# A change to a kernel

A Trainium2 kernel in Tile for eight cores. Each change is traced through the code before it is run; then its result is given, and at the end why.

## The inputs

From the reference program:

~~~python
kernel_name = 'mk_sandwich_d1_jaxref_r8_67650f'
_drawn_inputs = setup_float32
def setup_float32(seed: int=0):
    np.random.seed(seed)
    _w = jnp.asarray
    def _L0_attn_setup():
        import jax, jax.numpy as jnp
        import numpy as np
        B, T, C = (4, 512, 256)
        key = jax.random.key(0)
        k0, k1, k2, k3 = jax.random.split(key, 4)
        s = 0.02
        x = jax.random.normal(k0, (B, T, C), jnp.float32)
        W_act = jax.random.normal(k1, (C, 2 * C), jnp.float32) * s
        W_val = jax.random.normal(k2, (C, C), jnp.float32) * s
        W_rec = jax.random.normal(k3, (C, 2 * C), jnp.float32) * s
        return {'x': x, 'W_act': W_act, 'W_val': W_val, 'W_rec': W_rec}
    _L0_attn_in = _L0_attn_setup()
    def _L0_ffn_setup():
        import jax, jax.numpy as jnp
        import numpy as np
        B, S, H = (2, 64, 256)
        E, I, K = (64, 176, 6)
        NS = 2
        SH_I = I * NS
        key = jax.random.key(0)
        ks = jax.random.split(key, 6)
        s = 0.02
        return {'hidden_states': jax.random.normal(ks[0], (B, S, H), jnp.float32), 'gate_w': jax.random.normal(ks[1], (E, H), jnp.float32) * s, 'experts_w1': jax.random.normal(ks[2], (E, I, H), jnp.float32) * s, 'experts_w2': jax.random.normal(ks[3], (E, H, I), jnp.float32) * s, 'shared_gate_up': jax.random.normal(ks[4], (2 * SH_I, H), jnp.float32) * s, 'shared_down': jax.random.normal(ks[5], (H, SH_I), jnp.float32) * s}
    _L0_ffn_in = _L0_ffn_setup()
    _d = {'L0_attn_x': _L0_attn_in['x'], 'L0_attn_W_act': _L0_attn_in['W_act'], 'L0_attn_W_val': _L0_attn_in['W_val'], 'L0_attn_W_rec': _L0_attn_in['W_rec'], 'L0_ffn_gate_w': _L0_ffn_in['gate_w'], 'L0_ffn_experts_w1': _L0_ffn_in['experts_w1'], 'L0_ffn_experts_w2': _L0_ffn_in['experts_w2'], 'L0_ffn_shared_gate_up': _L0_ffn_in['shared_gate_up'], 'L0_ffn_shared_down': _L0_ffn_in['shared_down']}
    _x0 = _d['L0_attn_x']
    _d['L0_attn_x'] = jax.random.normal(jax.random.fold_in(jax.random.key(0), 1), (2, 512, 256), dtype=_x0.dtype)
    del _x0
    return _d
def setup_float32(seed=0):
    import zlib
    import numpy as np
    out = dict(_drawn_inputs(seed))
    spreads = {}
    factors = {}
    for name, (base, spread) in spreads.items():
        noise = np.random.default_rng([zlib.crc32(name.encode()), seed]).standard_normal(out[name].shape)
        drawn = base * np.exp(spread * noise) if base else spread * noise
        out[name] = jnp.asarray(drawn.astype(out[name].dtype))
    for name, factor in factors.items():
        out[name] = (out[name] * factor).astype(out[name].dtype)
    return out
def setup_inputs():
    return {k: jnp.asarray(v).astype(jnp.bfloat16) for k, v in setup_float32(0).items()}
~~~

## The kernel

This version passes the check below.

~~~python
import math
import numpy as np
import concourse.bass as bass
from concourse import mybir
BF = mybir.dt.bfloat16
F32 = mybir.dt.float32
OP = mybir.AluOpType
AF = mybir.ActivationFunctionType
ALL = [list(range(8))]
EPS = 1e-5
MAGIC = 12582912.0
NCH = 2
TC = 512 // NCH
OW = TC // 4
MT = TC // 128
NB = 8 * OW
KC = 11
def input_shard_spec():
    every = ("core_a", "core_b", "hbm")
    return {
        "L0_attn_x": ("core_a", None, None),
        "L0_ffn_experts_w1": (every, None, None),
        "L0_ffn_experts_w2": (every, None, None),
    }
def kernel(tc, ins, outs):
    nc = tc.nc
    x_d = ins["L0_attn_x"]
    wa_d, wv_d, wr_d = ins["L0_attn_W_act"], ins["L0_attn_W_val"], ins["L0_attn_W_rec"]
    gw_d = ins["L0_ffn_gate_w"]
    w1_d, w2_d = ins["L0_ffn_experts_w1"], ins["L0_ffn_experts_w2"]
    sg_d, sd_d = ins["L0_ffn_shared_gate_up"], ins["L0_ffn_shared_down"]
    out_d = outs[0]
    V, S, P, T, Y = nc.vector, nc.scalar, nc.gpsimd, nc.tensor, nc.sync
    table, act = S.preload_act_table_set, S.activation
    with (
        tc.sbuf_pool(name="w", bufs=1) as W,
        tc.sbuf_pool(name="a", bufs=1) as A,
        tc.sbuf_pool(name="st", bufs=1) as ST,
        tc.sbuf_pool(name="hs", bufs=11) as HS,
        tc.sbuf_pool(name="hc", bufs=11) as HC,
        tc.psum_pool(name="mm", bufs=4) as PM,
        tc.psum_pool(name="acc", bufs=1) as PA,
        tc.psum_pool(name="fr", bufs=1) as PF,
    ):
        x2g = [[A.tile([128, 8, OW], BF, name=f"x2g{c}{h}") for h in range(2)] for c in range(NCH)]
        cg = [A.tile([8, 8, OW], BF, name=f"cg{c}") for c in range(NCH)]
        rb = [[A.tile([128, 8, 2, OW], BF, name="rb0")]]
        rb.append([A.tile([128, 8, OW], BF, name=f"rb1{hh}") for hh in range(2)])
        og = [A.tile([OW, 8, 256], BF, name=f"og{c}") for c in range(NCH)]
        with tc.collective(
            replica_groups=ALL,
            shared_outs=[t[:] for t in x2g[0] + x2g[1] + cg + rb[0] + rb[1] + og],
            sems=4 * NCH + 2,
        ) as cc:
            with tc.manual_schedule():
                body(tc, nc, V, S, P, T, Y, W, A, ST, HS, HC, PM, PA, PF, cc, x2g, cg, rb, og,
                     x_d, wa_d, wv_d, wr_d, gw_d, w1_d, w2_d, sg_d, sd_d, out_d, act, table)
def body(tc, nc, V, S, P, T, Y, W, A, ST, HS, HC, PM, PA, PF, cc, x2g, cg, rb, og,
         x_d, wa_d, wv_d, wr_d, gw_d, w1_d, w2_d, sg_d, sd_d, out_d, act, table):
    uid = [0]
    def small(n):
        uid[0] += 1
        return ST.tile([128, n], F32, name=f"t{uid[0]}")
    xt = W.tile([128, 4, 256], BF, name="xt")
    xv = x_d.rearrange("o (q p) c -> p (o q) c", p=128)
    for c in range(NCH):
        Y.dma_start(out=xt[:, c * MT : c * MT + MT, :], in_=xv[:, c * MT : c * MT + MT, :])
    wa = W.tile([128, 2, 512], BF, name="wa")
    S.dma_start(out=wa[:], in_=wa_d.rearrange("(j two) k -> j two k", two=2))
    w1 = W.tile([128, KC, 256], BF, name="w1")
    w1v = w1_d.rearrange("e (j k) h -> (e j) k h", k=KC)
    Y.dma_start(out=w1[:, 0:6], in_=w1v[:, 0:6])
    wr = W.tile([128, 2, 512], BF, name="wr")
    Y.dma_start(out=wr[:], in_=wr_d.rearrange("(o p) k -> p o k", p=128))
    Y.dma_start(out=w1[:, 6:KC], in_=w1v[:, 6:KC])
    wv = W.tile([128, 2, 256], BF, name="wv")
    Y.dma_start(out=wv[:], in_=wv_d.rearrange("(o p) k -> p o k", p=128))
    cst_np = np.zeros((128, 2, OW), np.float32)
    turns = ((np.arange(OW) + 1) % 8) / 8.0
    cst_np[:, 0, :] = turns + 0.25
    cst_np[:, 1, :] = turns
    cst_d = nc.inline_tensor(cst_np.reshape(128, 2 * OW), name="phase_turns")
    cst = W.tile([128, 2, OW], F32, name="cst")
    Y.dma_start(out=cst[:].rearrange("p a b -> p (a b)"), in_=cst_d[:, :])
    gw = W.tile([64, 256], BF, name="gw")
    Y.dma_start(out=gw[:], in_=gw_d[:, :])
    w2 = W.tile([128, 2, 8, 176], BF, name="w2")
    for two in range(2):
        Y.dma_start(out=w2[:, two], in_=w2_d.rearrange("e (p two) i -> p two e i", two=2)[:, two])
    sg = W.tile([88, 2, 4, 256], BF, name="sg")
    Y.dma_start(out=sg[:], in_=sg_d.rearrange("(two p k) h -> p two k h", two=2, k=4))
    sd = W.tile([128, 2, 352], BF, name="sd")
    Y.dma_start(out=sd[:], in_=sd_d.rearrange("(o p) i -> p o i", p=128))
    idb = W.tile([128, 128], BF, name="idb")
    wz = W.tile([128, 512], BF, name="wz")
    V.memset(idb[:], 1.0)
    P.affine_select(
        out=idb[:], in_=idb[:], pattern=[[-1, 128]], compare_op=OP.is_equal,
        fill=0.0, base=0, channel_multiplier=1,
    )
    V.memset(wz[:], 0.0)
    table("natural_log_exp_and_others")
    pid_s = S.partition_id()
    pid_v = V.partition_id()
    pid_p = P.partition_id()
    tdst = W.tile([1, 16], BF, name="tdst")
    V.tensor_copy(tdst[:, 0:4], wz[0:1, bass.ds((pid_v % 4) * 2, 4)])
    S.copy(tdst[:, 4:8], wz[0:1, bass.ds((pid_s % 4) * 2, 4)])
    idf = W.tile([128, 128], F32, name="idf")
    V.memset(idf[:], 1.0)
    epst = W.tile([128, 1], F32, name="epst")
    V.memset(epst[:], EPS)
    mhalf = W.tile([128, 4], F32, name="mhalf")
    V.memset(mhalf[:], -0.5)
    xnT = A.tile([128, 2, 513], BF, name="xnT")
    V.memset(xnT[:, :, 0:1], 0.0)
    zer = W.tile([128, TC], F32, name="zer")
    V.memset(zer[:], 0.0)
    xo = A.tile([OW, NCH, 256], BF, name="xo")
    for c in range(NCH):
        P.dma_start(
            out=xo[:, c, :],
            in_=x_d[:, bass.ds((pid_p % 4) * OW + c * TC, OW), :].rearrange("o t c -> (o t) c"),
        )
    P.affine_select(
        out=idf[:], in_=idf[:], pattern=[[-1, 128]], compare_op=OP.is_equal,
        fill=0.0, base=0, channel_multiplier=1,
    )
    ind = W.tile([8, 8, 16], BF, name="ind")
    P.tensor_copy(ind[:], idb[0:8, 0:8].unsqueeze(2).broadcast_to([8, 8, 16]))
    def front(c, dt=F32):
        t = PF.tile([128, 512], F32, name=f"f{c}")
        return t[:] if dt == F32 else t[:].bitcast(dt)
    def mm(dt=F32):
        t = PM.tile([128, 512], F32, name="mm")
        return t[:] if dt == F32 else t[:].bitcast(dt)
    def warm(n, ps, w=512):
        for _ in range(n):
            T.matmul(ps[:, 0:w], wz[:, 0:128], wz[:, 0:w], start=True, stop=True)
    def hold(groups, ps):
        col, evacs = 0, []
        for jobs, dst in groups:
            c0, m = col, jobs[0].shape[1]
            for j in jobs:
                k = j.shape[0]
                T.transpose(ps[0:m, col : col + k], j, idb[0:k, 0:k])
                col += k
            src = ps[0:m, c0:col].rearrange("p (a b) -> p a b", b=dst.shape[2])
            evacs.append((dst, src))
        def done(eng):
            for dst, src in evacs:
                (V.tensor_copy if eng == "v" else S.copy)(dst, src)
        return done
    def transposes(jobs, dst, evac, bank=None):
        ps = mm(BF) if bank is None else front(bank, BF)
        col = 0
        for j in jobs:
            k, m = j.shape[0], j.shape[1]
            T.transpose(ps[0:m, col : col + k], j, idb[0:k, 0:k])
            col += k
        m = jobs[0].shape[1]
        src = ps[0:m, 0:col]
        if len(dst.shape) == 3:
            src = src.rearrange("p (a b) -> p a b", b=dst.shape[2])
        if evac is None:
            return lambda eng: (V.tensor_copy if eng == "v" else S.copy)(dst, src)
        if evac == "v":
            V.tensor_copy(dst, src)
        else:
            S.copy(dst, src)
    waT = W.tile([128, 2, 4, 128], BF, name="waT")
    wrT = W.tile([128, 4, 256], BF, name="wrT")
    wvT = W.tile([128, 2, 256], BF, name="wvT")
    gT = W.tile([128, 2, 64], F32, name="gT")
    w1T = W.tile([128, KC, 2, 128], BF, name="w1T")
    w2T = W.tile([128, KC, 2, 128], BF, name="w2T")
    sgT = W.tile([128, 2, 2, 4, 88], BF, name="sgT")
    sdT = W.tile([88, 4, 256], BF, name="sdT")
    def wr_jobs(kh):
        return (
            [wr[:, o, kc * 128 : kc * 128 + 128] for kc in (2 * kh, 2 * kh + 1) for o in range(2)],
            wrT[:, 2 * kh : 2 * kh + 2, :],
        )
    def f_wr(kh, ev):
        transposes(*wr_jobs(kh), ev)
    def f_wv(ev):
        return transposes([wv[:, o, ri::2] for ri in range(2) for o in range(2)], wvT[:], ev)
    def f_gw(ev):
        return transposes([gw[:, h * 128 : h * 128 + 128] for h in range(2)], gT[:], ev)
    def f_w1(n, ev):
        k0, k1 = 2 * n, min(KC, 2 * n + 2)
        return transposes(
            [w1[:, k, h * 128 : h * 128 + 128] for k in range(k0, k1) for h in range(2)],
            w1T[:, k0:k1].rearrange("p k h m -> p (k h) m"), ev,
        )
    def w2_jobs(k0, k1):
        return (
            [w2[:, two].rearrange("p e i -> p (e i)")[:, k::KC] for k in range(k0, k1) for two in range(2)],
            w2T[:, k0:k1].rearrange("p k h m -> p (k h) m"),
        )
    def f_w2(n, ev):
        return transposes(*w2_jobs(2 * n, 2 * n + 2), ev)
    def h_w2(k0, k1, bank):
        return hold([w2_jobs(k0, k1)], PA.tile([128, 512], F32, name=f"acc{bank}")[:].bitcast(BF))
    def h_sg(h):
        return hold(
            [([sg[:, gu, k, h * 128 : h * 128 + 128] for gu in range(2) for k in range(4)],
              sgT[:, h].rearrange("p g k m -> p (g k) m"))],
            mm(BF),
        )
    def h_sd():
        return hold(
            [([sd[:, o, k::4] for k in range(4) for o in range(2)],
              sdT[:].rearrange("p k (o m) -> p (k o) m", o=2))],
            mm(BF),
        )
    def var_eps(mv, n, rows):
        ve = small(n)
        V.tensor_scalar(ve[0:rows], mv[0:rows, :, 1], EPS, None, OP.add)
        return ve
    def rstd(ve, n, rows):
        rs = small(n)
        P.tensor_tensor(rs[0:rows], ve[0:rows], mhalf[0:rows, 0:n], OP.pow)
        return rs
    class Chunk:
        pass
    C = [Chunk() for _ in range(NCH)]
    for i, o in enumerate(C):
        o.c = i
    def ln_bn(o, which=range(MT)):
        if 0 in which:
            o.bs = small(MT * 6)[:].rearrange("p (n s) -> p n s", n=MT)
        for n in which:
            V.bn_stats(o.bs[:, n, :], xt[:, o.c * MT + n, :])
    def ln_rs(o):
        o.mv = small(MT * 2)[:].rearrange("p (n s) -> p n s", n=MT)
        for n in range(MT):
            V.bn_aggr(o.mv[:, n, :], o.bs[:, n, :])
        lv, o.rs = small(MT), small(MT)
        act(lv[:], o.mv[:, :, 1], AF.Ln, bias=epst[:])
        act(o.rs[:], lv[:], AF.Exp, scale=-0.5)
    xn = A.tile([128, 4, 256], BF, name="xn")
    def ln_xn(o, which=range(MT)):
        for n in which:
            i = o.c * MT + n
            V.tensor_scalar(
                xn[:, i, :], xt[:, i, :], o.mv[:, n, 0:1], o.rs[:, n : n + 1], OP.subtract, OP.mult
            )
    def ln_T(o):
        t0 = o.c * TC
        ps = front(o.c, BF)
        for h in range(2):
            for n in range(MT):
                i = o.c * MT + n
                T.transpose(
                    ps[:, h * TC + n * 128 : h * TC + n * 128 + 128],
                    xn[:, i, h * 128 : h * 128 + 128], idb[:],
                )
        o.xps = ps
        if o.c == 0:
            ln_Te(o)
    def ln_Te(o):
        t0 = o.c * TC
        V.tensor_copy(
            xnT[:, :, 1 + t0 : 1 + t0 + TC], o.xps[:, 0 : 2 * TC].rearrange("p (h t) -> p h t", h=2)
        )
        o.xoT = A.tile([128, 2, OW + 1], BF, name=f"xoT{o.c}")
        P.tensor_copy(o.xoT[:], xnT[:, :, bass.ds((pid_p % 4) * OW + t0, OW + 1)])
    def gate_mm(o):
        o.kp = front(o.c)
        for ri in range(2):
            for i, kc in enumerate((2, 3, 0, 1)):
                off = o.c * TC + (1 if kc >= 2 else 0)
                T.matmul(
                    o.kp[:, ri * TC : ri * TC + TC], waT[:, ri, kc, :], xnT[:, kc % 2, off : off + TC],
                    start=i == 0, stop=i == 3,
                )
    def new(o, name, shape, dt=F32):
        if getattr(o, name, None) is None:
            setattr(o, name, A.tile(shape, dt, name=f"{name}{o.c}"))
        return getattr(o, name)
    def g_relu(o):
        act(new(o, "kr", [128, 2, TC])[:].rearrange("p a t -> p (a t)"), o.kp[:, 0 : 2 * TC], AF.Relu)
    full = slice(0, TC)
    H0, H1 = slice(0, TC // 2), slice(TC // 2, TC)
    def g_exp(o, s=full):
        e = new(o, "e", [128, 2, TC])
        if hasattr(o, "kr"):
            src, o.em = o.kr[:], e
        else:
            src = o.kp[:, 0 : 2 * TC].rearrange("p (a t) -> p a t", a=2)
        act(e[:, :, s], src[:, :, s], AF.Exp, scale=-1.0)
    def g_min(o, s=full):
        V.tensor_scalar(new(o, "em", [128, 2, TC])[:, :, s], o.e[:, :, s], 1.0, None, OP.min)
    def g_ln(o, s=full):
        act(new(o, "lg", [128, 2, TC])[:, :, s], o.em[:, :, s], AF.Ln, bias=1.0)
    def g_w(o):
        P.tensor_tensor(new(o, "w", [128, TC])[:], o.lg[:, 0], o.lg[:, 1], OP.subtract)
    def g_sq(o, s=full):
        act(new(o, "sq", [128, 2, TC])[:, :, s], o.lg[:, :, s], AF.Exp, scale=-2.0)
    def g_q(o, s=full):
        V.tensor_tensor(new(o, "q", [128, TC])[:, s], o.sq[:, 0, s], o.sq[:, 1, s], OP.add)
    def g_L(o, s=full):
        act(new(o, "L", [128, TC])[:, s], o.q[:, s], AF.Ln)
    def carry(o, name, s, init):
        if s.start:
            return getattr(o, name)[:, s.start - 1 : s.start]
        return init if o.c == 0 else getattr(C[o.c - 1], name)[:, TC - 1 : TC]
    def g_M(o, s=full):
        m = new(o, "M", [128, TC])
        V.tensor_tensor_scan(m[:, s], o.L[:, s], o.L[:, s], carry(o, "M", s, -1e30), OP.max, OP.max)
    def g_SL(o, s=full):
        sl = new(o, "SL", [128, TC])
        V.tensor_tensor_scan(sl[:, s], o.L[:, s], o.M[:, s], carry(o, "SL", s, 0.0), OP.add, OP.subtract)
    def g_u(o):
        act(new(o, "u", [128, TC])[:], o.w[:], AF.Tanh, scale=0.5)
    def g_th(o):
        act(new(o, "th", [128, TC])[:], o.u[:], AF.Arctan)
    def g_TH(o):
        init = 0.0 if o.c == 0 else C[o.c - 1].TH[:, TC - 1 : TC]
        V.tensor_tensor_scan(new(o, "TH", [128, TC])[:], o.th[:], zer[:], init, OP.add, OP.add)
    def r_mm(o):
        o.rp = front(o.c)
        for i, kc in enumerate((2, 3, 0, 1)):
            off = 1 if kc >= 2 else 0
            T.matmul(
                o.rp[0:OW, 0:256], o.xoT[:, kc % 2, off : off + OW], wrT[:, kc, :],
                start=i == 0, stop=i == 3,
            )
    def r_sig(o):
        act(new(o, "rg", [OW, 256])[:], o.rp[0:OW, 0:256], AF.Sigmoid)
    def r_pow(o):
        P.tensor_tensor(new(o, "r2", [OW, 256])[:], o.rg[:], o.rg[:], OP.mult)
        P.tensor_tensor(new(o, "r4", [OW, 256])[:], o.r2[:], o.r2[:], OP.mult)
    def p_sn(o):
        own = bass.ds((pid_s % 4) * OW, OW)
        act(new(o, "sn", [128, OW])[:], o.SL[:, own], AF.Sigmoid, scale=-0.5)
    def p_sp(o):
        own = bass.ds((pid_s % 4) * OW, OW)
        act(new(o, "sp", [128, OW])[:], o.SL[:, own], AF.Sigmoid, scale=0.5)
    def p_rn(o):
        V.reciprocal(new(o, "rn", [128, OW])[:], o.sn[:])
    def p_mag(o):
        V.tensor_tensor(new(o, "Pm", [128, OW])[:], o.rn[:], o.sp[:], OP.mult)
    def p_ph(o):
        own = bass.ds((pid_v % 4) * OW, OW)
        V.scalar_tensor_tensor(
            new(o, "ph", [128, 2, OW])[:], o.TH[:, own].unsqueeze(1).broadcast_to([128, 2, OW]),
            1.0 / (2 * math.pi), cst[:], OP.mult, OP.add,
        )
    def p_nr(o):
        V.tensor_scalar(new(o, "nr", [128, 2, OW])[:], o.ph[:], MAGIC, MAGIC, OP.add, OP.subtract)
    def p_fr(o):
        V.tensor_tensor(new(o, "fr", [128, 2, OW])[:], o.ph[:], o.nr[:], OP.subtract)
    def p_sin(o):
        act(new(o, "cs", [128, 2, OW])[:], o.fr[:], AF.Sin, scale=6.283185)
    def v_mm(o):
        kv = new(o, "kv", [128, 2, OW], BF)
        V.tensor_tensor(kv[:], o.cs[:], o.Pm[:].unsqueeze(1).broadcast_to([128, 2, OW]), OP.mult)
        o.vp = front(o.c)
        for ri in range(2):
            T.matmul(o.vp[0:OW, 0:256], kv[:, ri, :], wvT[:, ri, :], start=ri == 0, stop=ri == 1)
    def a_at(o):
        V.scalar_tensor_tensor(
            new(o, "at", [OW, 256])[:], o.r4[:], 0.0625, o.vp[0:OW, 0:256], OP.max, OP.mult
        )
    def a_bn(o):
        o.abs = small(6)
        V.bn_stats(o.abs[0:OW], o.at[:])
    def a_ag(o):
        o.mv1 = small(2)[:].rearrange("p (n s) -> p n s", n=1)
        V.bn_aggr(o.mv1[0:OW, 0, :], o.abs[0:OW])
    def a_rs(o):
        o.rs1 = rstd(var_eps(o.mv1, 1, OW), 1, OW)
    def a_stats(o):
        a_at(o)
        a_bn(o)
        a_ag(o)
        a_rs(o)
    def xo_bn(o):
        o.xbs, o.xmv = small(6), small(2)
        V.bn_stats(o.xbs[0:OW], xo[:, o.c, :])
    def xo_ag(o):
        V.bn_aggr(o.xmv[0:OW], o.xbs[0:OW])
    def xo_sm(o):
        o.mxo, o.vxo, o.m2 = o.xmv[0:OW, 0:1], small(1)[0:OW], small(1)[0:OW]
        V.tensor_scalar(o.vxo, o.xmv[0:OW, 1:2], EPS, None, OP.add)
        V.tensor_scalar(o.m2, o.xmv[0:OW, 0:1], -2.0, None, OP.mult)
    def x_dot(o):
        dot = o.dot = small(1)[0:OW]
        V.scalar_tensor_tensor(
            new(o, "ax", [OW, 256])[:], o.at[:], 2.0 / 256.0, xo[:, o.c, :], OP.mult, OP.mult, accum_out=dot
        )
    def x_cov(o):
        o.cov = small(1)[0:OW]
        V.scalar_tensor_tensor(o.cov, o.mv1[0:OW, 0, 0:1], o.m2, o.dot, OP.mult, OP.add)
    def x_var(o):
        s1, s2 = small(1)[0:OW], small(1)[0:OW]
        rs1 = o.rs1[0:OW, 0:1]
        V.scalar_tensor_tensor(s1, o.mv1[0:OW, 0, 1:2], rs1, o.cov, OP.mult, OP.add)
        o.mx = small(1)
        V.scalar_tensor_tensor(o.mx[0:OW], o.mv1[0:OW, 0, 0:1], rs1, o.mxo, OP.mult, OP.add)
        V.scalar_tensor_tensor(s2, s1, rs1, o.vxo, OP.mult, OP.add)
        o.rs2 = small(1)
        P.tensor_tensor(o.rs2[0:OW], s2, mhalf[0:OW, 0:1], OP.pow)
    def x_sum(o):
        V.scalar_tensor_tensor(
            new(o, "xp1", [OW, 256])[:], o.at[:], o.rs1[0:OW, 0:1], xo[:, o.c, :], OP.mult, OP.add
        )
    def x_norm(o):
        V.tensor_scalar(
            new(o, "x2", [OW, 256])[:], o.xp1[:], o.mx[0:OW, 0:1], o.rs2[0:OW, 0:1],
            OP.subtract, OP.mult,
        )
    def x_T(o):
        o.xp = [front(o.c), mm()] if o.c == 0 else [front(o.c)] * 2
        o.xc = [0, 0] if o.c == 0 else [0, OW]
        for h in range(2):
            c = o.xc[h]
            T.transpose(o.xp[h][:, c : c + OW], o.x2[:, h * 128 : h * 128 + 128], idf[0:OW, 0:OW])
    def x_send(o):
        c = o.c
        x2b = new(o, "x2b", [128, 2, OW], BF)
        sems = [cc.sems[4 * c], cc.sems[4 * NCH + 1] if c == 0 else cc.sems[4 * c]]
        total = 0
        for h in range(2):
            if c == 0:
                V.tensor_copy(x2b[:, h, :], o.xp[h][:, 0:OW])
            elif h == 0:
                S.copy(x2b[:].rearrange("p a b -> p (a b)"), o.xp[0][:, 0 : 2 * OW])
            inc = cc.remote_dma_broadcast_einops(
                x2g[c][h][:], x2b[:, h, :], remote_sem=sems[h], repeat="R p f -> S p R f"
            )
            total += inc
            if c == 0:
                cc.wait_inc(sems[h], inc, acquire=[x2g[c][h][:]])
        if c:
            cc.wait_inc(sems[0], total, acquire=[t[:] for t in x2g[c]])
    def x_f32(o):
        x2f = new(o, "x2f", [128, 2, OW])
        if o.c:
            S.copy(x2f[:].rearrange("p a b -> p (a b)"), o.xp[0][:, 0 : 2 * OW])
        else:
            for h in range(2):
                V.tensor_copy(x2f[:, h, :], o.xp[h][:, 0:OW])
    def x_res(o):
        mr = small(1)
        V.tensor_tensor(mr[0:OW], o.mv1[0:OW, 0, 0:1], o.rs1[0:OW, 0:1], OP.mult)
        P.tensor_scalar(new(o, "x1", [OW, 256])[:], o.xp1[:], mr[0:OW, 0:1], None, OP.subtract)
    def t_mm(o):
        o.lp = front(o.c)
        for h in range(2):
            T.matmul(o.lp[0:OW, 0:64], o.x2f[:, h, :], gT[:, h, :], start=h == 0, stop=h == 1)
    def t_max(o):
        o.t8, o.nm = small(8), small(1)
        V.max(o.t8[0:OW], o.lp[0:OW, 0:64])
        V.tensor_scalar(o.nm[0:OW], o.t8[0:OW, 0:1], -0.5, None, OP.mult)
        V.tensor_scalar(new(o, "ms", [OW, 64])[:], o.lp[0:OW, 0:64], o.t8[0:OW, 5:6], None, OP.is_ge)
    def t_tanh(o):
        act(new(o, "tt", [OW, 64])[:], o.lp[0:OW, 0:64], AF.Tanh, bias=o.nm[0:OW], scale=0.5)
    def t_soft1(o):
        V.tensor_scalar(new(o, "dn", [OW, 64])[:], o.tt[:], -1.0, 1.0, OP.mult, OP.add)
        V.reciprocal(new(o, "rc", [OW, 64])[:], o.dn[:])
    def t_soft2(o):
        V.scalar_tensor_tensor(new(o, "ex", [OW, 64])[:], o.tt[:], 1.0, o.rc[:], OP.add, OP.mult)
    def t_soft3(o):
        o.den = small(1)
        V.scalar_tensor_tensor(
            new(o, "cw", [OW, 64])[:], o.ms[:], 1.0, o.ex[:], OP.mult, OP.mult, accum_out=o.den[0:OW]
        )
    def t_soft4(o):
        o.rd = small(1)
        V.reciprocal(o.rd[0:OW], o.den[0:OW])
    def t_soft5(o):
        V.tensor_scalar(new(o, "cb", [OW, 64], BF)[:], o.cw[:], o.rd[0:OW, 0:1], None, OP.mult)
    def t_send(o):
        c = o.c
        cT = new(o, "cT", [64, OW], BF)
        transposes([o.cb[:]], cT[:], "v", c)
        inc = cc.remote_dma_broadcast_einops(
            cg[c][:], cT[:], remote_sem=cc.sems[4 * c + 1], rearrange="R (S a) f -> S a R f"
        )
        cc.wait_inc(cc.sems[4 * c + 1], inc, acquire=[cg[c][:]])
    def s_up(o):
        s_mm(o)
        s_fin(o)
    def s_mm(o):
        gup = o.gup = mm()
        for gu in range(2):
            for k in range(4):
                for h in range(2):
                    T.matmul(
                        gup[0:88, (gu * 4 + k) * OW : (gu * 4 + k) * OW + OW], sgT[:, h, gu, k, :],
                        o.x2b[:, h, :], start=h == 0, stop=h == 1,
                    )
    def s_fin(o):
        gup = o.gup
        act(new(o, "sgs", [88, 4 * OW], BF)[:], gup[0:88, 0 : 4 * OW], AF.Silu)
        V.tensor_tensor(new(o, "su", [88, 4 * OW], BF)[:], gup[0:88, 4 * OW : 8 * OW], o.sgs[:], OP.mult)
    def e_uh(o, k, h):
        if h == 0:
            o.hp[k] = mm()
            o.hs[k] = HS.tile([128, 512], BF, name="hs")
        T.matmul(
            o.hp[k], w1T[:, k, h, :], x2g[o.c][h][:].rearrange("p r t -> p (r t)"),
            start=h == 0, stop=h == 1,
        )
    def e_up(o, k):
        for h in range(2):
            e_uh(o, k, h)
    def e_silu(o, k):
        act(o.hs[k][:], o.hp[k], AF.Silu)
    def up(o, k):
        e_up(o, k)
        e_silu(o, k)
    def e_cx(o):
        o.cp = mm()
        T.matmul(
            o.cp, ind[:].rearrange("e a b -> e (a b)"), cg[o.c][:].rearrange("e r t -> e (r t)"),
            start=True, stop=True,
        )
    def e_cxs(o):
        S.copy(new(o, "cx", [128, NB], BF)[:], o.cp)
    def e_cxd(o):
        Y.dma_start(
            out=new(o, "cx", [128, NB], BF)[:],
            in_=cg[o.c][:].rearrange("e r t -> e (r t)").unsqueeze(1).broadcast_to([8, 16, NB]),
        )
    def e_mul(o, k):
        hc = HC.tile([128, 512], BF, name="hc")
        V.tensor_tensor(hc[:], o.hs[k][:], o.cx[:], OP.mult)
        o.hc[k] = hc
    def e_dn(o, k, hh):
        if k == 0:
            o.acc[hh] = PA.tile([128, 512], F32, name=f"acc{hh}")
        T.matmul(o.acc[hh][:], w2T[:, k, hh, :], o.hc[k][:], start=k == 0, stop=k == KC - 1)
    def send_half(o, hh):
        sem = cc.sems[4 * o.c + 2 if hh == 0 else 4 * NCH]
        dst, ob = rb[o.c][hh], o.ob[hh]
        inc = cc.remote_dma_broadcast_einops(dst[:], ob[:], remote_sem=sem, rearrange="R P S F -> S P R F")
        cc.wait_inc(sem, inc, acquire=[dst[:]])
    def e_half(o):
        o.ob = [new(o, f"ob{hh}", [128, 8, OW], BF) for hh in range(2)]
        V.tensor_copy(o.ob[0][:], o.acc[0][:].rearrange("p (r t) -> p r t", r=8))
        send_half(o, 0)
    def e_dq(o, k, q):
        if k == 0:
            o.aq[q] = PA.tile([128, 512], F32, name="acc1") if q == 0 else PM.tile([128, 512], F32, name="mm")
        T.matmul(
            o.aq[q][:, 0:256], w2T[:, k, 1, :], o.hc[k][:, q * 256 : q * 256 + 256],
            start=k == 0, stop=k == KC - 1,
        )
    def e_quarter(o, q):
        src = o.aq[q][:, 0:256].rearrange("p (r t) -> p r t", r=4)
        S.copy(o.ob[1][:, 4 * q : 4 * q + 4], src)
        if q:
            send_half(o, 1)
    def e_down(o, k):
        if k == 0:
            o.ops = [PA.tile([128, 512], F32, name=f"acc{hh}") for hh in range(2)]
        for hh in range(2):
            T.matmul(o.ops[hh][:], w2T[:, k, hh, :], o.hc[k][:], start=k == 0, stop=k == KC - 1)
    def e_send(o):
        c = o.c
        ob = new(o, "ob", [128, 8, 2, OW], BF)
        src = [p[:].rearrange("p (r t) -> p r t", r=8) for p in o.ops]
        V.tensor_copy(ob[:, :, 0, :], src[0])
        S.copy(ob[:, :, 1, :], src[1])
        inc = cc.remote_dma_broadcast_einops(
            rb[c][0][:].rearrange("p r a b -> p r (a b)"), ob[:].rearrange("p r a b -> p r (a b)"),
            remote_sem=cc.sems[4 * c + 2], rearrange="R P S F -> S P R F",
        )
        cc.wait_inc(cc.sems[4 * c + 2], inc, acquire=[rb[c][0][:]])
    def z_sh(o):
        o.fp = front(o.c)
        for k in range(4):
            T.matmul(
                o.fp[0:OW, 0:256], o.su[:, k * OW : k * OW + OW], sdT[:, k, :],
                start=k == 0, stop=False, skip_group_check=True,
            )
    def z_sum(o):
        r = rb[o.c][0][:].rearrange("p r a b -> p r (a b)")
        s4 = new(o, "s4", [128, 4, 2 * OW])
        P.tensor_tensor(s4[:], r[:, 0:4], r[:, 4:8], OP.add)
        s2 = new(o, "s2", [128, 2, 2 * OW])
        P.tensor_tensor(s2[:], s4[:, 0:2], s4[:, 2:4], OP.add)
        s1 = new(o, "s1", [128, 2, OW], BF)
        P.tensor_tensor(s1[:].rearrange("p a b -> p (a b)"), s2[:, 0], s2[:, 1], OP.add)
        o.parts = [[s1[:, hh, :]] for hh in range(2)]
    def z_parts(o):
        r = rb[o.c][0]
        s4 = new(o, "s4", [128, 4, OW])
        V.tensor_tensor(s4[:], r[:, 0:4], r[:, 4:8], OP.add)
        s2 = new(o, "s2", [128, 2, OW])
        V.tensor_tensor(s2[:], s4[:, 0:2], s4[:, 2:4], OP.add)
        s1 = new(o, "s1", [128, OW], BF)
        V.tensor_tensor(s1[:], s2[:, 0], s2[:, 1], OP.add)
        o.parts = [[s1[:]], [rb[o.c][1][:, k] for k in range(8)]]
    def z_acc(o, halves=range(2)):
        fv = o.fp[0:OW, 0:256].rearrange("t (p two) -> t two p", two=2)
        for hh in halves:
            for i, part in enumerate(o.parts[hh]):
                T.matmul(
                    fv[:, hh, :], part, idb[:], start=False, stop=i == len(o.parts[hh]) - 1,
                    skip_group_check=True,
                )
    def z_bn(o):
        o.fbs = small(6)
        V.bn_stats(o.fbs[0:OW], o.fp[0:OW, 0:256])
    def z_stats(o):
        o.mv3 = mv = small(2)
        V.bn_aggr(mv[0:OW], o.fbs[0:OW])
        lv, o.rs3 = small(1), small(1)
        act(lv[0:OW], mv[0:OW, 1:2], AF.Ln, bias=epst[0:OW])
        act(o.rs3[0:OW], lv[0:OW], AF.Exp, scale=-0.5)
    def z_mix(o):
        act(new(o, "ns", [OW, 128])[:], o.fn[:, 0:128], AF.Copy, scale=o.rs3[0:OW, 0:1])
    def z_cen(o):
        V.tensor_scalar(new(o, "fn", [OW, 256])[:], o.fp[0:OW, 0:256], o.mv3[0:OW, 0:1], None, OP.subtract)
    def z_out(o):
        c = o.c
        oo = new(o, "oo", [OW, 256], BF)
        if c < NCH - 1:
            z_mix(o)
            P.tensor_tensor(oo[:, 0:128], o.ns[:], o.x1[:, 0:128], OP.add)
            V.scalar_tensor_tensor(
                oo[:, 128:256], o.fn[:, 128:256], o.rs3[0:OW, 0:1], o.x1[:, 128:256], OP.mult, OP.add
            )
        else:
            V.scalar_tensor_tensor(oo[:], o.fn[:], o.rs3[0:OW, 0:1], o.x1[:], OP.mult, OP.add)
        inc = cc.remote_dma_broadcast_einops(
            og[c][:], oo[:], remote_sem=cc.sems[4 * c + 3], repeat="R p f -> S p R f"
        )
        cc.wait_inc(cc.sems[4 * c + 3], inc, acquire=[og[c][:]])
    def z_store(o):
        c = o.c
        for b in range(2):
            eng = P if b else Y
            eng.dma_start(
                out=out_d[b].rearrange("(n q p) c -> n p q c", n=NCH, p=OW)[c],
                in_=og[c][:, 4 * b : 4 * b + 4, :],
            )
    for o in C:
        o.hs, o.hp, o.hc, o.acc, o.aq, o.cx = {}, {}, {}, {}, {}, None
    a, b = C
    warm(6, mm())
    ln_bn(a)
    ln_rs(a)
    transposes([wa[:, 0, kc * 128 : kc * 128 + 128] for kc in range(4)], waT[:, 0], "s")
    transposes([wa[:, 1, kc * 128 : kc * 128 + 128] for kc in range(4)], waT[:, 1], "s")
    ln_xn(a)
    ln_bn(b, [0])
    ln_T(a)
    ln_bn(b, [1])
    f_w1(0, "s")
    T_w1_1 = f_w1(1, None)
    T_w1_2 = f_w1(2, None)
    gate_mm(a)
    T_w1_1("v")
    T_w1_2("s")
    ln_rs(b)
    f_wr(0, "v")
    g_exp(a, H0)
    g_exp(a, H1)
    g_min(a, H0)
    g_min(a, H1)
    T_wr1 = transposes(*wr_jobs(1), None)
    ln_xn(b)
    ln_T(b)
    g_ln(a, H0)
    g_ln(a, H1)
    g_sq(a, H0)
    g_sq(a, H1)
    g_w(a)
    T_wr1("v")
    g_q(a, H0)
    g_L(a, H0)
    g_q(a, H1)
    g_L(a, H1)
    r_mm(a)
    table("sigmoid_and_others")
    g_M(a, H0)
    g_M(a, H1)
    g_SL(a, H0)
    g_SL(a, H1)
    T_wv = f_wv(None)
    T_w1_3 = f_w1(3, None)
    T_w1_4 = f_w1(4, None)
    T_w2_0 = f_w2(0, None)
    ln_Te(b)
    gate_mm(b)
    g_u(a)
    p_sn(a)
    g_th(a)
    p_sp(a)
    p_rn(a)
    r_sig(a)
    r_pow(a)
    g_TH(a)
    table("silu_and_others")
    p_mag(a)
    p_ph(a)
    p_nr(a)
    p_fr(a)
    T_wv("v")
    warm(1, PA.tile([128, 512], F32, name="acc0")[:])
    T_w1_5 = f_w1(5, None)
    p_sin(a)
    v_mm(a)
    T_w1_3("v")
    T_w1_4("v")
    g_relu(b)
    table("natural_log_exp_and_others")
    T_w2_1 = f_w2(1, None)
    T_gw = f_gw(None)
    r_mm(b)
    g_exp(b)
    g_ln(b)
    g_sq(b)
    T_w2_1("s")
    T_gw("s")
    a_at(a)
    xo_bn(a)
    a_bn(a)
    xo_ag(a)
    a_ag(a)
    xo_sm(a)
    a_rs(a)
    g_w(b)
    T_sga = h_sg(0)
    T_w2a = h_w2(4, 8, 0)
    T_w2b = h_w2(8, KC, 1)
    x_dot(a)
    T_w2_0("v")
    x_cov(a)
    x_var(a)
    g_q(b)
    spare = mm()
    warm(2, spare)
    g_L(b)
    table("sigmoid_and_others")
    x_sum(a)
    T_w1_5("v")
    x_norm(a)
    x_T(a)
    warm(5, spare)
    g_M(b)
    x_send(a)
    g_SL(b)
    g_u(b)
    r_sig(b)
    x_f32(a)
    g_th(b)
    t_mm(a)
    p_sn(b)
    p_sp(b)
    g_TH(b)
    t_max(a)
    T_sga("v")
    table("silu_and_others")
    p_ph(b)
    p_nr(b)
    p_fr(b)
    t_tanh(a)
    t_soft1(a)
    t_soft2(a)
    r_pow(b)
    for k in range(3):
        e_uh(a, k, 0)
    for k in range(3):
        e_uh(a, k, 1)
    e_silu(a, 0)
    e_silu(a, 1)
    t_soft3(a)
    t_soft4(a)
    p_sin(b)
    e_silu(a, 2)
    t_soft5(a)
    p_rn(b)
    up(a, 3)
    up(a, 4)
    up(a, 5)
    up(a, 6)
    t_send(a)
    p_mag(b)
    up(a, 7)
    up(a, 8)
    v_mm(b)
    T_w2a("v")
    xo_bn(b)
    up(a, 9)
    e_cx(a)
    e_cxs(a)
    up(a, 10)
    a_at(b)
    xo_ag(b)
    a_bn(b)
    xo_sm(b)
    a_ag(b)
    a_rs(b)
    T_w2b("v")
    T_sgb = h_sg(1)
    T_sd = h_sd()
    e_mul(a, 0)
    e_mul(a, 1)
    e_mul(a, 2)
    x_dot(b)
    x_cov(b)
    e_mul(a, 3)
    e_down(a, 0)
    x_var(b)
    e_down(a, 1)
    T_sgb("s")
    T_sd("s")
    e_mul(a, 4)
    e_down(a, 2)
    x_sum(b)
    e_mul(a, 5)
    e_down(a, 3)
    x_norm(b)
    e_mul(a, 6)
    e_down(a, 4)
    e_down(a, 5)
    x_T(b)
    x_send(b)
    x_f32(b)
    e_mul(a, 7)
    e_down(a, 6)
    e_mul(a, 8)
    e_down(a, 7)
    t_mm(b)
    t_max(b)
    t_tanh(b)
    e_mul(a, 9)
    e_down(a, 8)
    t_soft1(b)
    up(b, 0)
    e_mul(a, 10)
    t_soft2(b)
    e_down(a, 9)
    up(b, 1)
    t_soft3(b)
    t_soft4(b)
    t_soft5(b)
    e_down(a, 10)
    up(b, 2)
    t_send(b)
    e_cxd(b)
    e_send(a)
    up(b, 3)
    up(b, 4)
    s_mm(a)
    s_fin(a)
    up(b, 5)
    up(b, 6)
    z_sum(a)
    x_res(a)
    x_res(b)
    up(b, 7)
    up(b, 8)
    e_mul(b, 0)
    up(b, 9)
    e_mul(b, 1)
    up(b, 10)
    s_mm(b)
    e_mul(b, 2)
    e_dn(b, 0, 0)
    e_mul(b, 3)
    e_dn(b, 1, 0)
    s_fin(b)
    e_dq(b, 0, 0)
    e_dq(b, 1, 0)
    for k in range(4, KC):
        e_mul(b, k)
        e_dn(b, k - 2, 0)
        e_dq(b, k - 2, 0)
    for k in range(KC - 2, KC):
        e_dn(b, k, 0)
    e_half(b)
    for k in range(KC - 2, KC):
        e_dq(b, k, 0)
    table("natural_log_exp_and_others")
    e_quarter(b, 0)
    for k in range(KC):
        e_dq(b, k, 1)
    z_parts(b)
    z_sh(a)
    z_acc(a)
    e_quarter(b, 1)
    z_bn(a)
    z_stats(a)
    z_cen(a)
    z_sh(b)
    z_acc(b, [0])
    z_acc(b, [1])
    z_bn(b)
    z_out(a)
    z_stats(b)
    z_cen(b)
    z_out(b)
    z_store(a)
    z_store(b)
~~~

## The check

Each version is built for the chip and then run in the instruction-level simulator with its race detector on. The run must end, and the outputs must be finite and agree with the reference within bounds. A version can fail by a data race, a semaphore race, a deadlock, NaN or inf, wrong values, a read of memory that it has not written, or a refusal by the build. The simulator fills memory that was never written with NaN and refuses most reads of bytes that still belong to an earlier tile. Tile gives a tile its slot at its first write; tiles of one tag take their slots in the order in which the code first writes them, while other ready work may be reordered; a deadlock over slots is found when the kernel is built.

## Change 1, to the kernel above

~~~diff
--- before.py
+++ after.py
@@ -45,17 +45,19 @@
         x2g = [[A.tile([128, 8, OW], BF, name=f"x2g{c}{h}") for h in range(2)] for c in range(NCH)]
         cg = [A.tile([8, 8, OW], BF, name=f"cg{c}") for c in range(NCH)]
         rb = [[A.tile([128, 8, 2, OW], BF, name="rb0")]]
-        rb.append([A.tile([128, 8, OW], BF, name=f"rb1{hh}") for hh in range(2)])
+        rb.append([A.tile([128, 8, OW], BF, name="rb10"), A.tile([128, OW], BF, name="rb11")])
+        ob1 = A.tile([128, 8, OW], BF, name="ob11")
         og = [A.tile([OW, 8, 256], BF, name=f"og{c}") for c in range(NCH)]
         with tc.collective(
             replica_groups=ALL,
             shared_outs=[t[:] for t in x2g[0] + x2g[1] + cg + rb[0] + rb[1] + og],
+            shared_ins=[ob1[:]],
             sems=4 * NCH + 2,
         ) as cc:
             with tc.manual_schedule():
-                body(tc, nc, V, S, P, T, Y, W, A, ST, HS, HC, PM, PA, PF, cc, x2g, cg, rb, og,
+                body(tc, nc, V, S, P, T, Y, W, A, ST, HS, HC, PM, PA, PF, cc, x2g, cg, rb, og, ob1,
                      x_d, wa_d, wv_d, wr_d, gw_d, w1_d, w2_d, sg_d, sd_d, out_d, act, table)
-def body(tc, nc, V, S, P, T, Y, W, A, ST, HS, HC, PM, PA, PF, cc, x2g, cg, rb, og,
+def body(tc, nc, V, S, P, T, Y, W, A, ST, HS, HC, PM, PA, PF, cc, x2g, cg, rb, og, ob1,
          x_d, wa_d, wv_d, wr_d, gw_d, w1_d, w2_d, sg_d, sd_d, out_d, act, table):
     uid = [0]
     def small(n):
@@ -537,10 +539,16 @@
     def send_half(o, hh):
         sem = cc.sems[4 * o.c + 2 if hh == 0 else 4 * NCH]
         dst, ob = rb[o.c][hh], o.ob[hh]
-        inc = cc.remote_dma_broadcast_einops(dst[:], ob[:], remote_sem=sem, rearrange="R P S F -> S P R F")
-        cc.wait_inc(sem, inc, acquire=[dst[:]])
+        if hh:
+            inc = cc.remote_dma_broadcast_einops(
+                dst[:], ob[:], remote_sem=sem, reduce="R P S F -> S P F", op=OP.add
+            )
+            cc.wait_inc(sem, inc, acquire=[dst[:]], acquire_for_writing=[ob[:]])
+        else:
+            inc = cc.remote_dma_broadcast_einops(dst[:], ob[:], remote_sem=sem, rearrange="R P S F -> S P R F")
+            cc.wait_inc(sem, inc, acquire=[dst[:]])
     def e_half(o):
-        o.ob = [new(o, f"ob{hh}", [128, 8, OW], BF) for hh in range(2)]
+        o.ob = [new(o, "ob0", [128, 8, OW], BF), ob1]
         V.tensor_copy(o.ob[0][:], o.acc[0][:].rearrange("p (r t) -> p r t", r=8))
         send_half(o, 0)
     def e_dq(o, k, q):
@@ -595,7 +603,7 @@
         V.tensor_tensor(s2[:], s4[:, 0:2], s4[:, 2:4], OP.add)
         s1 = new(o, "s1", [128, OW], BF)
         V.tensor_tensor(s1[:], s2[:, 0], s2[:, 1], OP.add)
-        o.parts = [[s1[:]], [rb[o.c][1][:, k] for k in range(8)]]
+        o.parts = [[s1[:]], [rb[o.c][1][:]]]
     def z_acc(o, halves=range(2)):
         fv = o.fp[0:OW, 0:256].rearrange("t (p two) -> t two p", two=2)
         for hh in halves:
~~~

### Trace

1. The hunks in the diff's order:
   - `rb[1]` becomes `rb10` [128, 8, 64] and `rb11` [128, 64]; `ob1` [128, 8, 64] is made in pool A under the name `ob11`.
   - The collective gains `shared_ins=[ob1[:]]`; `sems` stays at 4*2+2 = 10.
   - `body` gains the parameter `ob1` after `og`, in the call and in the definition.
   - `send_half` with `hh` = 1 sends with `reduce="R P S F -> S P F", op=OP.add`, and its wait gains `acquire_for_writing=[ob[:]]`. The `hh` = 0 branch keeps the old two lines.
   - `e_half` takes `ob0` through `new` and uses `ob1` as the second entry.
   - `z_parts` lists one block for the second half instead of eight.

2. Names and space. Before, `new(o, f"ob{hh}", ...)` for chunk b gave `ob01` and `ob11`. Now `new(o, "ob0", ...)` still gives `ob01`, and `ob11` comes from `kernel`. Could two tiles carry the name `ob11`? No remaining line calls `new` with `ob1`, so only one is made. `rb11` falls from 8*64*2 = 1024 bytes per partition to 128, so pool A shrinks by 896 bytes before padding. The list `rb[1]` still has two entries, so `rb[0] + rb[1]` in `shared_outs` still names every receiving tile. Call and definition agree in argument order.

3. Shapes of the reduce. OW = 256/4 = 64. The source is `ob[:]`, per core P = 128, S = 8, F = 64. With the core axis R in front, the pattern's left side is (8, 128, 8, 64). The right side `S P F` is (8, 128, 64): destination core S receives [128, 64], which is `rb11[:]`. Core 0 should get the sum over R of block 0, core 3 that of block 3, core 7 that of block 7. The old call delivered on core S a [P, R, F] tile holding the same blocks, which were then summed over R. The sum has moved and its terms have not.

4. Who writes `ob1` before it is read? `e_quarter(b, 0)` runs `S.copy(o.ob[1][:, 0:4], src)` and `e_quarter(b, 1)` runs `S.copy(o.ob[1][:, 4:8], src)`; only then does `if q:` call `send_half(o, 1)`. Each source is `o.aq[q][:, 0:256]`, seen as (4, 64), so all eight blocks are written. `e_half(b)`, which binds `o.ob`, precedes both quarters in the body. No block is left as NaN on the core that wrote it.

5. Readiness on peers. Could core 3 read core 6's `ob1` before core 6's second quarter has been copied? In a reduction the sources are other cores' tiles, which is why `ob1` is declared in `shared_ins`. The tile is allocated beside the shared outputs, before the collective opens, so it has a fixed place on every core. The send names `ob[:]` as its input after both copies, so the local dependency is visible. How the peers' ready signals are formed is not printed; nothing in the printed lines bypasses the declared input.

6. Reuse of `ob1` and the wait. The wait now reads `cc.wait_inc(sem, inc, acquire=[dst[:]], acquire_for_writing=[ob[:]])`. It acquires the destination for `z_acc`, and returns the shared source. Is `ob1` written again? `e_half` and `e_quarter` are called for b only, and each quarter once, so no later write meets a peer's read. The `hh` = 0 tile `ob01` stays local and pushed, and is also written once.

7. Semaphores. Chunk a uses 0, 1, 2, 3 and 9; chunk b uses 4, 5, 6 and 7; the second half uses index `4 * NCH` = 8. Index 8 has one send and one wait, with the `inc` that the send itself returns. A smaller count of senders under the reduction would therefore change the increment and the wait together. No second stream can fill this wait.

8. Does the destination need a starting value? An accumulate that adds onto `rb11` would need zeros there, and no line writes any. The call states a reduction over R from the sources to the destination, not an addition to old contents, and the declared `shared_ins` fits reading all eight sources. The Trainium skill's page on DMA lists an elementwise ADD over streams in the collective-compute unit, used for AllReduce, so the operation exists in the datapath. That page also warns that an accumulating DMA beside another access of the same bytes can lose writes; here one reduction feeds `rb11` and nothing else writes it.

9. The reader. `z_parts(b)` now gives `[[s1[:]], [rb[o.c][1][:]]]`. In `z_acc(b, [1])` the inner loop makes one trip with i = 0, `stop` true since len - 1 = 0. The stationary operand is [128, 64], the moving one `idb` [128, 128], and the output `fv[:, 1, :]` is [64, 128], with a step of two columns. Before, eight trips added blocks 0, 1, ..., 7 in fp32 in PSUM. One matmul adding the delivered sum gives the same value but for rounding to bf16.

10. Accumulation state in the bank. `z_sh(b)` starts with `start=k == 0` over columns 0 to 255, and sets the bits there. `z_acc(b, [0])` adds `s1` to the even columns, and `z_acc(b, [1])` adds to the odd ones without `start`. The Trainium skill's PSUM page states that a matmul without `first_mm` adds where the bit is set. Seven fewer matmuls leave the flags unchanged in effect; the bank `f1` has no other group between.

11. Precision. The sum of eight partials now lands in bf16, and may be rounded on the way. The first half already rounds its sum to bf16 in `s1`. Errors of a few parts in a thousand on the routed contribution enter a normalisation over 256 columns and an output in bf16. That is comparable with the rounding already present. Whether the builder objects to a bf16 `op=OP.add` cannot be settled from the printed lines.

12. Forecast. The riskiest new access is the peers' read of `ob1` by the reduction. It is closed on the printed side by `shared_ins=[ob1[:]]`, by both copies preceding `send_half(o, 1)`, and by the single wait on index 8 that acquires `rb11` and releases `ob1`. Shapes, names, reader and semaphore use agree, and no fault was reached. What remains is a refusal of the bf16 reduction by the builder, possible but unsupported by a line. The version is expected to pass.

Verdict before the run: it passes the check (chance of passing: 69 in 100).

### Result

The version failed with a data race.

~~~text
concourse.bass_interp.WorkerRaceCondition: Worker process crashed during simulation: 1 (exit code 1), 2 (exit code 1), 3 (exit code 1), 4 (exit code 1), 5 (exit code 1), 6 (exit code 1), 7 (exit code 1), 8 (exit code 1)
Worker 1 raised bass_rust.RaceCondition: Multi-core race on ob11_127: prior op issued by core 0, current op issued by core 6 (detected on core 0)
READ(ob11_127) without proper synchronization with prior op WRITE(ob11_127) which is core 0 Activation instruction #71, but this READ is only synchronized with core 0 Activation instructions through #59.
Prior Instruction I-980 : ACT TensorCopy wait:S[PE_88]>=282 out=[dt.bfloat16@ob11_127_set+256:[[512, 128], [1, 256]]] in=[dt.float32@mm_955_set:[[512, 128], [1, 256]]]  update:S[Activation_88]++1 layer=timed_kernel
Current Instruction I-981 :  PL RemoteDMABroadcastHostgenTriggerAnt wait:S[Activation_88]>=70 out=[dt.bfloat16@rb11_126_set:[[64, 128], [1, 64]]] in=[dt.bfloat16@ob11_127_set:[[512, 128], [1, 512]]] contiguous_bytes=128 remote_sem=109 remote_sem_name=collective_8_88 local_sem_update=SyncUpdate(sync_type='semaphore', id=132, ant_name='DMAHOSTGEN1_88', update_mode='sem-add-imm', update_value=16, update_reg=None) src_stride_d=128 src_stride_i=262144 src_stride_j=0 dst_stride_s=0 dst_stride_i=262144 dst_stride_j=0 dim_i=128 dim_j=1 dst_shared=False cce=1 cce_dtype=6 replica_group_size=8 port_peer_ [cut]
Prior Instruction Traceback:
File "kernel.py", line 58, in kernel
body(tc, nc, V, S, P, T, Y, W, A, ST, HS, HC, PM, PA, PF, cc, x2g, cg, rb, og, ob1,
File "kernel.py", line 897, in body
e_quarter(b, 1)
File "kernel.py", line 563, in e_quarter
S.copy(o.ob[1][:, 4 * q : 4 * q + 4], src)
~~~

## Trying a fix

The message, cut at its end, says core 6's pull reads core 0's `ob11` without waiting for the write, core 0's Activation #71, the copy in `e_quarter(b, 1)`. Core 6 knows core 0 only through #59, likely the copy in `e_send(a)`, learnt when Pool read `rb0` in `z_sum(a)`. The line with `reduce=` made the send a read of all eight sources. The printed Activation wait, >=70, concerns the issuing core; `shared_ins` evidently supplied no signal after the later copy. A repair must make each core announce its finished `ob1` and hold the pull for all announcements. A push out of block 7 follows the second copy and, through ACT order, the first. Its wait gets `block_collective=True`, since a plain declaration that acquires only the push's destination would not hold the pull. No other `reduce=` is printed.

~~~diff
--- before.py
+++ after.py
@@ -46,5 +46,6 @@
         cg = [A.tile([8, 8, OW], BF, name=f"cg{c}") for c in range(NCH)]
         rb = [[A.tile([128, 8, 2, OW], BF, name="rb0")]]
-        rb.append([A.tile([128, 8, OW], BF, name="rb10"), A.tile([128, OW], BF, name="rb11")])
+        rb.append([A.tile([128, 8, OW], BF, name="rb10"), A.tile([128, OW], BF, name="rb11"),
+                   A.tile([128, 8, OW], BF, name="rb12")])
         ob1 = A.tile([128, 8, OW], BF, name="ob11")
         og = [A.tile([OW, 8, 256], BF, name=f"og{c}") for c in range(NCH)]
@@ -53,5 +54,5 @@
             shared_outs=[t[:] for t in x2g[0] + x2g[1] + cg + rb[0] + rb[1] + og],
             shared_ins=[ob1[:]],
-            sems=4 * NCH + 2,
+            sems=4 * NCH + 3,
         ) as cc:
             with tc.manual_schedule():
@@ -541,4 +542,9 @@
         dst, ob = rb[o.c][hh], o.ob[hh]
         if hh:
+            flag, ready = rb[o.c][2], cc.sems[4 * NCH + 2]
+            inc = cc.remote_dma_broadcast_einops(
+                flag[:], ob[:, 7, :], remote_sem=ready, repeat="R p f -> S p R f"
+            )
+            cc.wait_inc(ready, inc, acquire=[flag[:]], block_collective=True)
             inc = cc.remote_dma_broadcast_einops(
                 dst[:], ob[:], remote_sem=sem, reduce="R P S F -> S P F", op=OP.add
~~~

Each core's push reads bytes of its second copy, so the 16 counts on index 10 arrive after all eight cores have written `ob1`. The Pool wait then stands before the pull. Every core pushes before it waits, so no cycle is seen. The new tile has the shape of an `x2g` tile and costs 1024 bytes per partition, against 896 freed. Risks are the eleventh semaphore, an unread destination, and a fault in the reduction's completion hidden so far. Chance of passing: 77 in 100.

The patched version passed the check.

The run confirms that the push from block 7, with its blocking wait, orders every peer's copies before the pull; the bf16 reduction, the eleventh semaphore and the unread `rb12` also pass. The patched version was not run on a chip. The patch cures the fault for the check and keeps the reduction. It gives up the freed space, since `rb12` takes 1024 bytes per partition, and holds later collective operations too. That #59 is the copy in `e_send(a)` stays a likely reading.

## Why change 1 failed

The rule that decides the case is settled from the tools' source: a `reduce=` broadcast is a read, in which each receiver pulls its slice from all eight cores' sources. Every core's last write of its source therefore has to be ordered before every peer's pull. Before the change the second half was a push: each core read only its own `ob`, its local wait protected that read, and the receivers' count of 16 protected the blocks that `z_acc` took from `rb[1][1]`.

On a chip. The checker objects to this, and by the code harm to the result on a chip can follow too: nothing holds a core's pull until a slower peer's copy in `e_quarter(b, 1)` is written, so the sum in `rb11` can take old bytes (not run).

The trace in hindsight. Step 5 went wrong. It asked whether core 3 could read core 6's `ob1` too early, which was the right question, then closed it with "the local dependency is visible" and "nothing in the printed lines bypasses the declared input". A local dependency orders only the issuing core's own copies. The step needed a line carrying core 6's `e_quarter(b, 1)` to core 3 before the pull; between that copy and `send_half(o, 1)` the code had none. Step 12 repeated the closure through `shared_ins` and the order of the copies.

Step 6 named rightly what the wait lists, but not what it counts. Under `reduce=`, `remote_sem` counts the peers' reads of this core's source, 64 in all. It is not an arrival count for `rb11`; the message shows a separate `local_sem_update` of 16 for the DMA itself. Step 7 considered a smaller count of senders, while the count is one of reads and is larger; its point that the increment and the wait change together holds. The patched version keeps this wait as it was and passes, so the wait was not a second fault for the check. The worry in steps 11 and 12 over a refused bf16 sum was not borne out: the patched version keeps that sum too.

To carry over. For any `reduce=` broadcast, such as one that replaces a push (`rearrange=`), find for each source tile the signal that carries every peer's last write to the reader; a wait on the reader's own engines and the `wait_inc` on the reduction's own `remote_sem` do not supply it.
